# Vector-engine statistics in the first layer: splitting the two layer-norm statistics passes around one shared drain

A Trainium2 kernel in raw Bass, reviewed for correctness before it was run.

## The reference

~~~python
import numpy as np
import jax
import jax.numpy as jnp
def _softmax(x, axis=-1):
    return jax.nn.softmax(x, axis=axis)
def _gelu(x):
    return jax.nn.gelu(x, approximate=True)
def _silu(x):
    return jax.nn.silu(x)
def _sigmoid(x):
    return jax.nn.sigmoid(x)
def _layernorm(x, axis=-1, eps=1e-05):
    m = jnp.mean(x, axis=axis, keepdims=True)
    v = jnp.var(x, axis=axis, keepdims=True)
    return (x - m) / jnp.sqrt(v + eps)
def _scatter_add(tgt, idx, src, axis=0):
    return tgt.at[idx].add(src)
def _segment_sum(src, seg, n):
    return jax.ops.segment_sum(src, seg, n)
kernel_name = 'mk_xattn_ffn_d2_seqx_r8_5345d4'
def setup_inputs(seed: int=0):
    np.random.seed(seed)
    _w = jnp.asarray
    def _rec_inputs():
        import jax
        import jax.numpy as jnp
        _rk = jax.random.key(seed)
        x = -0.0003929 + 0.9999 * jax.random.normal(jax.random.fold_in(_rk, 1), (128, 64, 128), jnp.float32)
        _lenS = 64 - jax.random.randint(jax.random.fold_in(_rk, 7), (128,), 0, max(1, 64 // 4) + 1, jnp.int32)
        _lenS2 = 64 - jax.random.randint(jax.random.fold_in(_rk, 8), (128,), 0, max(1, 64 // 4) + 1, jnp.int32)
        _ctx_1024P = jax.random.normal(jax.random.fold_in(_rk, 11), (128, 16, 128), jnp.float32)
        _ctx_1024c = jax.random.dirichlet(jax.random.fold_in(_rk, 511), 0.3 * jnp.ones((16,), jnp.float32), (128, 64))
        _ctx_1024t = jnp.einsum('bsk,bkd->bsd', _ctx_1024c, _ctx_1024P)
        _ctx_1024t = _ctx_1024t * jax.lax.rsqrt(jnp.mean(jnp.square(_ctx_1024t)) + 1e-12) * 0.953939
        ctx_1024 = 2.81802e-05 + 1.00001 * (_ctx_1024t + 0.3 * jax.random.normal(jax.random.fold_in(_rk, 611), (128, 64, 128), jnp.float32))
        return (x, ctx_1024)
    x, ctx_1024 = _rec_inputs()
    def _L0_xattn_setup():
        import jax, jax.numpy as jnp
        import numpy as np
        import math
        D_MODEL = 128
        N_HEADS = 16
        C = 1
        B, L = (8, 256)
        def _glorot(key, fan):
            lim = np.sqrt(6.0 / (fan + fan)).astype(np.float32)
            return jax.random.uniform(key, (fan, fan), jnp.float32, -lim, lim)
        key = jax.random.key(seed)
        ks = jax.random.split(key, 7)
        queries = jax.random.normal(ks[0], (B, L, D_MODEL), jnp.float32)
        keys = jax.random.normal(ks[1], (B, L, D_MODEL), jnp.float32)
        values = jax.random.normal(ks[2], (B, L, D_MODEL), jnp.float32)
        wq = _glorot(ks[3], D_MODEL)
        wk = _glorot(ks[4], D_MODEL)
        wv = _glorot(ks[5], D_MODEL)
        wo = _glorot(ks[6], D_MODEL)
        return {'queries': queries, 'keys': keys, 'values': values, 'wq': wq, 'wk': wk, 'wv': wv, 'wo': wo}
    _L0_xattn_all = _L0_xattn_setup()
    _L0_xattn_in = {k: v for k, v in _L0_xattn_all.items() if k in ('wq', 'wk', 'wv', 'wo')}
    del _L0_xattn_all
    def _L0_ffn_setup():
        import jax, jax.numpy as jnp
        import numpy as np
        EPS = 1e-05
        def rmsnorm(x):
            return x * jax.lax.rsqrt(jnp.mean(x * x, axis=-1, keepdims=True) + EPS)
        def act_quant(x):
            scale = 127.0 / jnp.clip(jnp.max(jnp.abs(x), axis=-1, keepdims=True), 1e-05)
            q = jnp.clip(jnp.round(x * scale), -128.0, 127.0) / scale
            return x + jax.lax.stop_gradient(q - x)
        def weight_quant(w):
            scale = 1.0 / jnp.clip(jnp.mean(jnp.abs(w)), 1e-05)
            q = jnp.clip(jnp.round(w * scale), -1.0, 1.0) / scale
            return w + jax.lax.stop_gradient(q - w)
        def bitlinear(x, w, b):
            xq = act_quant(rmsnorm(x))
            wq = weight_quant(w)
            return jnp.einsum('bsd,fd->bsf', xq, wq) + b
        key = jax.random.key(seed)
        k0, k1, k2 = jax.random.split(key, 3)
        B, S, D, F = (2, 1024, 128, 512)
        x = jax.random.normal(k0, (B, S, D), dtype=jnp.float32)
        w1 = jax.random.normal(k1, (F, D), dtype=jnp.float32) * (1.0 / np.sqrt(D))
        b1 = jnp.zeros((F,), dtype=jnp.float32)
        w2 = jax.random.normal(k2, (D, F), dtype=jnp.float32) * (1.0 / np.sqrt(F))
        b2 = jnp.zeros((D,), dtype=jnp.float32)
        return {'x': x, 'w1': w1, 'b1': b1, 'w2': w2, 'b2': b2}
    _L0_ffn_all = _L0_ffn_setup()
    _L0_ffn_in = {k: v for k, v in _L0_ffn_all.items() if k in ('w1', 'b1', 'w2', 'b2')}
    del _L0_ffn_all
    def _L1_xattn_setup():
        import jax, jax.numpy as jnp
        import numpy as np
        DIM = 128
        DIM_HEAD = 64
        HEADS = 16
        INNER = DIM_HEAD * HEADS
        EPS = 1e-05
        def layer_norm(x, g, b):
            m = jnp.mean(x, axis=-1, keepdims=True)
            v = jnp.mean(jnp.square(x - m), axis=-1, keepdims=True)
            return (x - m) * jax.lax.rsqrt(v + EPS) * g + b
        key = jax.random.key(seed)
        ks = jax.random.split(key, 8)
        B, N_IMG, N_LAT = (4, 512, 64)
        std = 1.0 / np.sqrt(DIM)
        return {'image_embeds': jax.random.normal(ks[0], (B, N_IMG, DIM), dtype=jnp.float32), 'latents': jax.random.normal(ks[1], (B, N_LAT, DIM), dtype=jnp.float32), 'ln1_g': jnp.ones((DIM,), jnp.float32), 'ln1_b': jnp.zeros((DIM,), jnp.float32), 'ln2_g': jnp.ones((DIM,), jnp.float32), 'ln2_b': jnp.zeros((DIM,), jnp.float32), 'Wq': jax.random.normal(ks[2], (DIM, INNER), dtype=jnp.float32) * std, 'Wkv': jax.random.normal(ks[3], (DIM, 2 * INNER), dtype=jnp.float32) * std, 'Wo': jax.random.normal(ks[4], (INNER, DIM), dtype=jnp.float32) * std}
    _L1_xattn_all = _L1_xattn_setup()
    _L1_xattn_in = {k: v for k, v in _L1_xattn_all.items() if k in ('ln1_g', 'ln1_b', 'ln2_g', 'ln2_b', 'Wq', 'Wkv', 'Wo')}
    del _L1_xattn_all
    def _L1_ffn_setup():
        import jax, jax.numpy as jnp
        import numpy as np
        N_EMBED = 128
        FFN_HIDDEN = 512
        NUM_EXPERTS = 8
        TOP_K = 2
        key = jax.random.key(seed)
        ks = jax.random.split(key, 8)
        d, f, E = (N_EMBED, FFN_HIDDEN, NUM_EXPERTS)
        s_d = 1.0 / np.sqrt(d)
        s_f = 1.0 / np.sqrt(f)
        return {'x': jax.random.normal(ks[0], (2, 256, d), dtype=jnp.float32), 'Wg': jax.random.uniform(ks[1], (d, E), jnp.float32, -s_d, s_d), 'bg': jax.random.uniform(ks[2], (E,), jnp.float32, -s_d, s_d), 'W1': jax.random.uniform(ks[3], (E, d, f), jnp.float32, -s_d, s_d), 'b1': jax.random.uniform(ks[4], (E, f), jnp.float32, -s_d, s_d), 'W2': jax.random.uniform(ks[5], (E, f, d), jnp.float32, -s_f, s_f), 'b2': jax.random.uniform(ks[6], (E, d), jnp.float32, -s_f, s_f)}
    _L1_ffn_all = _L1_ffn_setup()
    _L1_ffn_in = {k: v for k, v in _L1_ffn_all.items() if k in ('Wg', 'bg', 'W1', 'b1', 'W2', 'b2')}
    del _L1_ffn_all
    return {'x': x, 'ctx_1024': ctx_1024, 'L0_xattn_wq': _L0_xattn_in['wq'], 'L0_xattn_wk': _L0_xattn_in['wk'], 'L0_xattn_wv': _L0_xattn_in['wv'], 'L0_xattn_wo': _L0_xattn_in['wo'], 'L0_ffn_w1': _L0_ffn_in['w1'], 'L0_ffn_b1': _L0_ffn_in['b1'], 'L0_ffn_w2': _L0_ffn_in['w2'], 'L0_ffn_b2': _L0_ffn_in['b2'], 'L1_xattn_ln1_g': _L1_xattn_in['ln1_g'], 'L1_xattn_ln1_b': _L1_xattn_in['ln1_b'], 'L1_xattn_ln2_g': _L1_xattn_in['ln2_g'], 'L1_xattn_ln2_b': _L1_xattn_in['ln2_b'], 'L1_xattn_Wq': _L1_xattn_in['Wq'], 'L1_xattn_Wkv': _L1_xattn_in['Wkv'], 'L1_xattn_Wo': _L1_xattn_in['Wo'], 'L1_ffn_Wg': _L1_ffn_in['Wg'], 'L1_ffn_bg': _L1_ffn_in['bg'], 'L1_ffn_W1': _L1_ffn_in['W1'], 'L1_ffn_b1': _L1_ffn_in['b1'], 'L1_ffn_W2': _L1_ffn_in['W2'], 'L1_ffn_b2': _L1_ffn_in['b2']}
def reference(x, ctx_1024, L0_xattn_wq, L0_xattn_wk, L0_xattn_wv, L0_xattn_wo, L0_ffn_w1, L0_ffn_b1, L0_ffn_w2, L0_ffn_b2, L1_xattn_ln1_g, L1_xattn_ln1_b, L1_xattn_ln2_g, L1_xattn_ln2_b, L1_xattn_Wq, L1_xattn_Wkv, L1_xattn_Wo, L1_ffn_Wg, L1_ffn_bg, L1_ffn_W1, L1_ffn_b1, L1_ffn_W2, L1_ffn_b2):
    import jax
    import jax.numpy as jnp
    def _L0_xattn_ref(queries, keys, values, wq, wk, wv, wo):
        import jax, jax.numpy as jnp
        import numpy as np
        import math
        D_MODEL = 128
        N_HEADS = 16
        C = 1
        B, L = (8, 256)
        def _glorot(key, fan):
            lim = np.sqrt(6.0 / (fan + fan)).astype(np.float32)
            return jax.random.uniform(key, (fan, fan), jnp.float32, -lim, lim)
        Bv, Lv, _ = queries.shape
        H = N_HEADS
        Dh = D_MODEL // N_HEADS
        Q = (queries @ wq).reshape(Bv, Lv, H, Dh).transpose(0, 2, 3, 1)
        K = (keys @ wk).reshape(Bv, Lv, H, Dh).transpose(0, 2, 3, 1)
        V = (values @ wv).reshape(Bv, Lv, H, Dh).transpose(0, 2, 3, 1)
        corr = jnp.fft.irfft(jnp.fft.rfft(Q, axis=-1) * jnp.conj(jnp.fft.rfft(K, axis=-1)), n=Lv, axis=-1)
        k_top = int(math.floor(C * math.log(Lv)))
        top_vals, top_idx = jax.lax.top_k(corr, k_top)
        w = jax.nn.softmax(top_vals, axis=-1)
        t = jnp.arange(Dh)
        out = jnp.zeros_like(V)
        for i in range(k_top):
            gather_idx = (t[None, None, :] - top_idx[..., i]) % Dh
            rolled = jnp.take_along_axis(V, gather_idx[..., None], axis=2)
            out = out + w[..., i, None] * rolled
        out = out.transpose(0, 2, 1, 3).reshape(Bv, Lv, D_MODEL)
        return out @ wo
    def _L0_ffn_ref(x, w1, b1, w2, b2):
        import jax, jax.numpy as jnp
        import numpy as np
        EPS = 1e-05
        def rmsnorm(x):
            return x * jax.lax.rsqrt(jnp.mean(x * x, axis=-1, keepdims=True) + EPS)
        def act_quant(x):
            scale = 127.0 / jnp.clip(jnp.max(jnp.abs(x), axis=-1, keepdims=True), 1e-05)
            q = jnp.clip(jnp.round(x * scale), -128.0, 127.0) / scale
            return x + jax.lax.stop_gradient(q - x)
        def weight_quant(w):
            scale = 1.0 / jnp.clip(jnp.mean(jnp.abs(w)), 1e-05)
            q = jnp.clip(jnp.round(w * scale), -1.0, 1.0) / scale
            return w + jax.lax.stop_gradient(q - w)
        def bitlinear(x, w, b):
            xq = act_quant(rmsnorm(x))
            wq = weight_quant(w)
            return jnp.einsum('bsd,fd->bsf', xq, wq) + b
        h = bitlinear(x, w1, b1)
        h = jax.nn.gelu(h, approximate=False)
        return bitlinear(h, w2, b2)
    def _L1_xattn_ref(image_embeds, latents, ln1_g, ln1_b, ln2_g, ln2_b, Wq, Wkv, Wo):
        import jax, jax.numpy as jnp
        import numpy as np
        DIM = 128
        DIM_HEAD = 64
        HEADS = 16
        INNER = DIM_HEAD * HEADS
        EPS = 1e-05
        def layer_norm(x, g, b):
            m = jnp.mean(x, axis=-1, keepdims=True)
            v = jnp.mean(jnp.square(x - m), axis=-1, keepdims=True)
            return (x - m) * jax.lax.rsqrt(v + EPS) * g + b
        B, S_lat, _ = latents.shape
        x = layer_norm(image_embeds, ln1_g, ln1_b)
        l = layer_norm(latents, ln2_g, ln2_b)
        q = l @ Wq
        kv_in = jnp.concatenate([x, l], axis=1)
        kv = kv_in @ Wkv
        k, v = jnp.split(kv, 2, axis=-1)
        def to_heads(t):
            return t.reshape(t.shape[0], t.shape[1], HEADS, DIM_HEAD).transpose(0, 2, 1, 3)
        q, k, v = (to_heads(q), to_heads(k), to_heads(v))
        scale = 1.0 / np.sqrt(np.sqrt(DIM_HEAD))
        w = jnp.einsum('bhqd,bhkd->bhqk', q * scale, k * scale)
        w = jax.nn.softmax(w.astype(jnp.float32), axis=-1).astype(q.dtype)
        out = jnp.einsum('bhqk,bhkd->bhqd', w, v)
        out = out.transpose(0, 2, 1, 3).reshape(B, S_lat, INNER)
        return out @ Wo
    def _L1_ffn_ref(x, Wg, bg, W1, b1, W2, b2):
        import jax, jax.numpy as jnp
        import numpy as np
        N_EMBED = 128
        FFN_HIDDEN = 512
        NUM_EXPERTS = 8
        TOP_K = 2
        gate_scores = jax.nn.softmax(x @ Wg + bg, axis=-1)
        topk_scores, topk_idx = jax.lax.top_k(gate_scores, TOP_K)
        topk_scores = topk_scores / (jnp.sum(topk_scores, axis=-1, keepdims=True) + 1e-08)
        onehot = jax.nn.one_hot(topk_idx, NUM_EXPERTS, dtype=x.dtype)
        combine_w = jnp.einsum('bsk,bske->bse', topk_scores, onehot)
        output = jnp.zeros_like(x)
        for e in range(NUM_EXPERTS):
            h = jax.nn.gelu(x @ W1[e] + b1[e])
            y = h @ W2[e] + b2[e]
            output = output + y * combine_w[..., e:e + 1]
        return output
    x = x + _L0_xattn_ref(_layernorm(x, axis=-1), ctx_1024, ctx_1024, L0_xattn_wq, L0_xattn_wk, L0_xattn_wv, L0_xattn_wo)
    x = x + _L0_ffn_ref(_layernorm(x, axis=-1), L0_ffn_w1, L0_ffn_b1, L0_ffn_w2, L0_ffn_b2)
    x = x + _L1_xattn_ref(ctx_1024, _layernorm(x, axis=-1), L1_xattn_ln1_g, L1_xattn_ln1_b, L1_xattn_ln2_g, L1_xattn_ln2_b, L1_xattn_Wq, L1_xattn_Wkv, L1_xattn_Wo)
    x = x + _L1_ffn_ref(_layernorm(x, axis=-1), L1_ffn_Wg, L1_ffn_bg, L1_ffn_W1, L1_ffn_b1, L1_ffn_W2, L1_ffn_b2)
    return x
_drawn_inputs = setup_inputs
def setup_inputs(seed=0):
    import zlib
    import numpy as np
    out = dict(_drawn_inputs(seed))
    spreads = {'L0_ffn_b1': (0.0, 0.1),
     'L0_ffn_b2': (0.0, 0.1),
     'L1_xattn_ln1_g': (1.0, 0.2),
     'L1_xattn_ln1_b': (0.0, 0.1),
     'L1_xattn_ln2_g': (1.0, 0.2),
     'L1_xattn_ln2_b': (0.0, 0.1)}
    factors = {'L1_ffn_bg': 3.303, 'L1_ffn_b1': 7.459, 'L1_ffn_b2': 5.267}
    for name, (base, spread) in spreads.items():
        noise = np.random.default_rng([zlib.crc32(name.encode()), seed]).standard_normal(out[name].shape)
        drawn = base * np.exp(spread * noise) if base else spread * noise
        out[name] = jnp.asarray(drawn.astype(out[name].dtype))
    for name, factor in factors.items():
        out[name] = (out[name] * factor).astype(out[name].dtype)
    return out
~~~

## The kernel before

This version failed with a data race:

~~~text
RaceCondition: Single-core race (core 0)
WRITE(a_bn) without proper synchronization with prior op READ(a_bn) which is DVE instruction #32, but this WRITE is only synchronized with DVE instructions through #31.
Prior Instruction I-1145 : DVE BNStatsAggregate out=[dt.float32@a_mv_set:[[8, 128], [1, 2]]] in=[dt.float32@a_bn_set:[[24, 128], [1, 6]]] 
Current Instruction I-1150 : DVE BNStats wait:S[a_x_loaded1]>=16 out=[dt.float32@a_bn_set:[[24, 128], [1, 6]]] in=[dt.float32@x_set+512:[[8192, 128], [1, 128]]] 
~~~

Parts that the change does not touch are left out, as marked.

~~~python
import numpy as np
import concourse.bass as bass
from concourse import mybir
from contextlib import ExitStack
F32 = mybir.dt.float32
BF16 = mybir.dt.bfloat16
F16 = mybir.dt.float16
I32 = mybir.dt.int32
U32 = mybir.dt.uint32
ALU = mybir.AluOpType
ACT = mybir.ActivationFunctionType
AX = mybir.AxisListType
P = 128
BATCH, SEQ, D = 128, 64, 128
TILES = BATCH * SEQ // P
GT = 4
GROUPS = TILES // GT
NSEQ = 2 * GT
FF = 512
KB = FF // P
HEADS1 = 16
EXPERTS = 8
TOP = 4
EPS = 1e-5
ROUND = 12582912.0
C_DQ, C_DK, C_INV, C_ID, C_HM, C_IE, C_I8, C_ROW, C_DC = 0, 128, 384, 640, 768, 896, 928, 936, 1000
C_TRI, C_ONE, C_DST, C_IT, C_R0, C_N0 = 1001, 1129, 1257, 1385, 1457, 1465
C_ALL = 1473
# ... lines 29 to 84 left out
def load_weights(nc, s, dram):
# ... lines 86 to 91 left out
    with ExitStack() as ctx:
        sb = lambda name, shape, dt=F32: ctx.enter_context(nc.sbuf_tensor(name, shape, dt))
# ... lines 94 to 200 left out
                src = wq[:] if n < 2 else wkv[:]
                at = 512 * (n if n < 2 else n - 2)
                if n >= 2:
                    pe.wait_ge(pr_tc, n - 1)
                for k in range(4):
                    last = pe.transpose(s.pb[2 + n % 2][:, P * k:P * k + P], src[:, at + P * k:at + P * k + P], s.ident)
                last.then_inc(pr_t, 1)
            pe.wait_ge(pr_tc, 6)
            for n in range(8):
                if n >= 2:
                    pe.wait_ge(pr_mc, n - 1)
                for k in range(4):
                    h = 8 * (n % 4 // 2) + 2 * k + n % 2
                    rows = slice(64 * (h % 2), 64 * (h % 2) + 64)
                    a, b = (wT[rows, 0, h // 2, :], wT[rows, 1, h // 2, :]) if n < 4 else (wT[rows, 2, h // 2, :], wo[rows, h // 2, :])
                    last = pe.matmul(s.pb[4 + n % 2][:, P * k:P * k + P], a, b, start=True, stop=True)
                last.then_inc(pr_m, 1)
def first_layer(nc, s, dram):
    sem = s.sem
    x_loaded = [sem(f"a_x_loaded{n}") for n in range(2)]
    c_loaded = [sem(f"a_c_loaded{n}") for n in range(2)]
    a_names = ("stats xn spec spec_copied qk kk_copied prod corr top ev exp weights mix ct ct_copied vt vt_copied "
               "rows rows_copied mixed mixed_copied out x1")
    b_names = "mv r1 amax scale q qt qt_copied h inverse diagonal gelu sq amax2 scale2 q2 q2t q2t_copied product x2 xb2"
    ma = {n: sem("a_" + n) for n in a_names.split()}
    mb = {n: sem("b_" + n) for n in b_names.split()}
    w_in, w_high, w_split = [sem(n) for n in ("moe_w_in", "moe_w_high", "moe_w_split")]
    with ExitStack() as ctx:
        sb = lambda name, shape, dt=F32: ctx.enter_context(nc.sbuf_tensor(name, shape, dt))
        cs = [sb(f"a_ctx{n}", [P, GT, D]) for n in range(2)]
        xn = [sb(f"a_xn{n}", [P, GT, D]) for n in range(2)]
        spec = [sb(f"a_spec{n}", [P, GT, 3, P]) for n in range(2)]
        kk = [sb(f"a_kk{n}", [P, 4, P]) for n in range(2)]
        prod = [sb(f"a_prod{n}", [P, NSEQ, P]) for n in range(2)]
        mix = [sb(f"a_mix{n}", [P, NSEQ, P]) for n in range(2)]
        ct = sb("a_ctxT", [P, GT * P])
        vt = sb("a_vT", [P, GT * P])
        rows_sb = sb("a_rows", [P, NSEQ, SEQ])
        mixed = sb("a_mixed", [P, NSEQ, SEQ])
        bsa = sb("a_bn", [P, GT, 6])
        mva = sb("a_mv", [P, GT, 2])
        rstd = sb("a_rstd", [P, GT])
        corr = sb("a_corr", [P, NSEQ, SEQ])
        v8 = sb("a_top8", [P, NSEQ, 8])
        ix = sb("a_idx8", [P, NSEQ, 8], U32)
        ev = sb("a_ev", [P, NSEQ, TOP])
        ew = sb("a_ew", [P, NSEQ, TOP])
        wsum = sb("a_wsum", [P, NSEQ])
        roll = sb("a_roll", [P, NSEQ, TOP], I32)
        hit = sb("a_hit", [P, NSEQ * 8, TOP])
        wts = sb("a_weights", [P, NSEQ, 8])
        bst = sb("b_bn", [P, GT, 6])
        mv = sb("b_mv", [P, GT, 2])
        tmp = sb("b_tmp", [P, GT])
        rr = sb("b_rr", [P, GT])
        am = sb("b_amax", [P, GT])
        mx = sb("b_mx", [P, GT])
        qs = sb("b_qs", [P, GT])
        deq = [sb(f"b_deq{n}", [P, GT]) for n in range(2)]
        xc = sb("b_xc", [P, GT, D])
        xr = sb("b_xr", [P, GT, D])
        qb = [sb(f"b_q{n}", [P, GT, D], BF16) for n in range(2)]
        qt = [sb(f"b_qt{n}", [P, GT * P], BF16) for n in range(2)]
        inv = sb("b_inverse", [P, GT])
        diag = sb("b_diagonal", [P, GT, P])
        ge = [sb(f"b_gelu{n}", [P, GT, FF]) for n in range(2)]
        junk = sb("b_junk", [P, 2, FF])
        ssq = sb("b_ssq", [P, GT])
        am2 = sb("b_amax2", [P, GT])
        tmp2 = sb("b_tmp2", [P, GT])
        mx2 = sb("b_mx2", [P, GT])
        qs2 = sb("b_qs2", [P, GT])
        deq2 = [sb(f"b_deq2{n}", [P, GT]) for n in range(2)]
        q2 = [sb(f"b_q2{n}", [P, GT, FF], BF16) for n in range(2)]
        q2t = [sb(f"b_q2t{n}", [P, 2, KB, P], BF16) for n in range(2)]
        stage = sb("moe_stage", [P, 2, FF])
        block = ctx.enter_context(nc.Block())
        SP_B = HB = s.pb[0:2]
        QQ, KK, CORR, MIX, CV, OUTB = s.pb[2:8]
        T2 = [KK[:].bitcast(BF16), QQ[:].bitcast(BF16)]
        QT = KK[:].bitcast(BF16)
        cv = dram["ctx_1024"].rearrange("(t two) s d -> two s t d", two=2)
        xv = dram["x"].rearrange("(t two) s d -> (two s) t d", two=2)
        LO, HI, LAST = 10, 14, GROUPS + 4
        def at(i, k, off):
            v = 2 * i + k + off
            return None if known(i) and not 0 <= v < GROUPS else (v, (k + off) % 2, i + (k + off) // 2)
        @block.sync
        def _(sp):
            slots = s.xs.bitcast(I32)
            size = P * FILL
            starts = list(range(0, XROWS, size))
            for g in range(GROUPS):
                k = g % 2
                if g >= 2:
                    sp.wait_ge(ma["ct"], g - 1)
                sp.dma_start(s.xg(g), xv[:, bass.ts(g, GT), :]).then_inc(x_loaded[k], 16)
                sp.dma_start(cs[k][0:64, :, :], cv[1, :, bass.ts(g, GT), :]).then_inc(c_loaded[k], 16)
                sp.dma_start(cs[k][64:128, :, :], cv[0, :, bass.ts(g, GT), :]).then_inc(c_loaded[k], 16)
                if g >= 2:
                    for row in starts[(g - 2) * len(starts) // 14:(g - 1) * len(starts) // 14]:
                        p = min(P, (XROWS - row) // FILL)
                        sp.dma_start(slots[row:row + p * FILL, :].rearrange("(p f) w -> p f w", f=FILL), s.fill[0:p, :, :]).then_inc(s.slots_filled, 16)
            sp.wait_ge(s.slots_filled, 16 * len(starts))
        @block.gpsimd
        def _(pool):
            def norm(g, k):
                pool.wait_ge(ma["stats"], g + 1)
                pool.tensor_tensor(rstd[:], mva[:, :, 1], s.eps[:, 0:GT], ALU.add)
                pool.drain()
                pool.tensor_tensor(rstd[:], rstd[:], s.mhalf[:, 0:GT], ALU.pow)
                wait(pool, ma["spec"], 4 * (g - 1))
                pool.tensor_tensor(xn[k][:], s.xg(g), rep(mva[:, :, 0], 2, D), ALU.subtract)
                pool.drain()
                pool.tensor_tensor(xn[k][:], xn[k][:], rep(rstd[:], 2, D), ALU.mult).then_inc(ma["xn"], 1)
            def spread(g, k):
                pool.wait_ge(ma["weights"], g + 1)
                wait(pool, ma["rows"], g - 1)
                pool.tensor_tensor(mix[k][:].rearrange("p b (h e) -> p b h e", e=8), rep(wts[:], 2, 16),
                                   rep(s.headmask.rearrange("p (h e) -> p h e", e=8), 1, NSEQ), ALU.mult).then_inc(ma["mix"], 1)
            def diagonal(g):
                pool.wait_ge(mb["inverse"], g + 1)
                wait(pool, mb["h"], 4 * g)
                pool.tensor_tensor(diag[:], rep(s.ident, 1, GT), rep(inv[:], 2, P), ALU.mult).then_inc(mb["diagonal"], 1)
            def row_scale(g, k):
                pool.wait_ge(mb["mv"], g + 1)
                pool.tensor_tensor(tmp[:], mv[:, :, 1], s.one_eps[:, 0:GT], ALU.mult)
                pool.drain()
                pool.tensor_scalar(tmp[:], tmp[:], EPS * EPS, None, ALU.add)
                pool.drain()
                wait(pool, mb["gelu"], 4 * (g - 1))
                pool.tensor_tensor(rr[:], tmp[:], s.mhalf[:, 0:GT], ALU.pow)
                pool.drain()
                pool.wait_ge(mb["amax"], g + 1)
                pool.tensor_tensor(mx[:], am[:], rr[:], ALU.mult)
                pool.drain()
                pool.tensor_scalar(mx[:], mx[:], 1e-5, None, ALU.max).then_inc(mb["r1"], 1)
                pool.drain()
                pool.tensor_scalar(deq[k][:], mx[:], 1.0 / 127.0, None, ALU.mult)
                pool.drain()
                pool.tensor_scalar(deq[k][:], deq[k][:], s.bit_ws[:, 0:1], None, ALU.mult).then_inc(mb["scale"], 1)
            def add_bias(i, k, g):
                if at(i, k, -4):
                    pool.wait_ge(mb["q2"], at(i, k, -4)[0] + 1)
                pool.tensor_tensor(s.xg(g), s.xg(g), rep(s.bit_b2[:], 1, GT), ALU.add).then_inc(mb["xb2"], 1)
            def hidden_scale(g, k):
                pool.wait_ge(mb["sq"], 4 * g + 4)
                pool.tensor_tensor(tmp2[:], ssq[:], s.eps_ff[:, 0:GT], ALU.add)
                pool.drain()
                pool.tensor_scalar(tmp2[:], tmp2[:], 1.0 / FF, None, ALU.mult)
                pool.drain()
                pool.tensor_tensor(tmp2[:], tmp2[:], s.mhalf[:, 0:GT], ALU.pow)
                pool.drain()
                wait(pool, mb["x2"], g - 1)
                pool.wait_ge(mb["amax2"], 4 * g + 4)
                pool.tensor_tensor(mx2[:], am2[:], tmp2[:], ALU.mult)
                pool.drain()
                pool.tensor_scalar(mx2[:], mx2[:], 1e-5, None, ALU.max)
                pool.drain()
                pool.tensor_scalar(deq2[k][:], mx2[:], 1.0 / 127.0, None, ALU.mult)
                pool.drain()
                pool.tensor_scalar(deq2[k][:], deq2[k][:], s.bit_ws[:, 1:2], None, ALU.mult).then_inc(mb["scale2"], 1)
            def split_weights(i, k, e):
                pool.wait_ge(w_high, e + 1)
                for part in range(2):
                    last = pool.tensor_tensor(s.wts[:, 2 * part + 1, FF * e:FF * e + FF], stage[:, part, :], s.wts[:, 2 * part, FF * e:FF * e + FF], ALU.subtract)
                last.then_inc(w_split, 1)
            def step(i, k):
                if a := at(i, k, -1):
                    spread(a[0], a[1])
                if a := at(i, k, -2):
                    row_scale(a[0], a[1])
                if a := at(i, k, -3):
                    add_bias(i, k, a[0])
                if a := at(i, k, 1):
                    norm(a[0], a[1])
                if known(i) and 0 < 2 * i + k <= EXPERTS:
                    split_weights(i, k, 2 * i + k - 1)
                if a := at(i, k, -3):
                    hidden_scale(a[0], a[1])
                if a := at(i, k, -2):
                    diagonal(a[0])
            norm(0, 0)
            walk(pool, 0, LAST, 2, LO, HI, step)
        @block.vector
        def _(dve):
            def stats(g, k, i):
                dve.wait_ge(x_loaded[k], 16 * (i + 1))
                for j in range(GT):
                    dve.bn_stats(bsa[:, j, :], s.xg(g)[:, j, :])
                dve.drain()
                for j in range(GT):
                    last = dve.bn_aggr(mva[:, j, :], bsa[:, j, :])
                last.then_inc(ma["stats"], 1)
            def product(g, k, h):
                dve.wait_ge(ma["kk_copied"], 2 * g + h + 1)
                if h == 0:
                    wait(dve, ma["corr"], g - 1)
                dve.tensor_tensor(prod[k][:, 4 * h:4 * h + 4, :], QQ[:].rearrange("p (b c) -> p b c", b=4), kk[h][:],
                                  ALU.mult).then_inc(ma["prod"], 1)
            def choose(g):
                if known(g):
                    dve.wait_ge(ma["top"], g + 1)
                for b in range(NSEQ):
                    dve.max(v8[:, b, :], corr[:, b, :])
                dve.drain()
                for b in range(NSEQ):
                    dve.max_index(ix[:, b, :], v8[:, b, :], corr[:, b, :])
                dve.tensor_tensor(ev[:], v8[:, :, 0:TOP], v8[:, :, 0:1].broadcast_to([P, NSEQ, TOP]), ALU.subtract).then_inc(ma["ev"], 1)
                dve.drain()
                dve.tensor_scalar(roll[:], ix[:, :, 0:TOP], -1.0, s.chan, ALU.mult, ALU.add)
                dve.drain()
                dve.tensor_scalar(roll[:], roll[:], 7, None, ALU.bitwise_and)
                dve.drain()
                dve.tensor_tensor(hit[:].rearrange("p (b e) i -> p b e i", b=NSEQ), rep(roll[:], 2, 8), rep(s.iota_e, 1, NSEQ), ALU.is_equal)
            def weigh(g):
                dve.wait_ge(ma["exp"], g + 1)
                dve.tensor_reduce(wsum[:], ew[:], AX.X, ALU.add)
                dve.tensor_tensor(hit[:].rearrange("p (b e) i -> p b e i", b=NSEQ), hit[:].rearrange("p (b e) i -> p b e i", b=NSEQ),
                                  rep(ew[:], 2, 8), ALU.mult)
                dve.drain()
                dve.reciprocal(wsum[:], wsum[:])
                wait(dve, ma["mix"], g)
                dve.tensor_reduce(wts[:].rearrange("p b e -> p (b e)"), hit[:], AX.X, ALU.add)
                dve.drain()
                dve.tensor_tensor(wts[:], wts[:], rep(wsum[:], 2, 8), ALU.mult).then_inc(ma["weights"], 1)
            def add_mixed(g):
                dve.wait_ge(ma["out"], g + 1)
                dve.tensor_tensor(s.xg(g), s.xg(g), MIX[:].rearrange("p (j d) -> p j d", j=GT), ALU.add).then_inc(ma["x1"], 1)
            def prepare(g):
                for j in range(GT):
                    dve.bn_stats(bst[:, j, :], s.xg(g)[:, j, :])
                dve.drain()
                for j in range(GT):
                    last = dve.bn_aggr(mv[:, j, :], bst[:, j, :])
                last.then_inc(mb["mv"], 1)
            def centre(g):
                dve.tensor_tensor(xc[:], s.xg(g), mv[:, :, 0:1].broadcast_to([P, GT, D]), ALU.subtract)
                dve.drain()
                dve.tensor_reduce(am[:], xc[:], AX.X, ALU.max, apply_absolute_value=True).then_inc(mb["amax"], 1)
            def quantise(g, k):
                dve.wait_ge(mb["r1"], g + 1)
                dve.reciprocal(qs[:], mx[:])
                dve.drain()
                dve.scalar_tensor_tensor(qs[:], qs[:], 127.0, rr[:], ALU.mult, ALU.mult)
                dve.drain()
                for j in range(GT):
                    dve.tensor_scalar(xr[:, j, :], xc[:, j, :], qs[:, j:j + 1], ROUND, ALU.mult, ALU.add)
                dve.drain()
                wait(dve, mb["qt"], g - 1)
                dve.tensor_scalar(qb[k][:], xr[:], ROUND, None, ALU.subtract).then_inc(mb["q"], 1)
            def add_out(g, k):
                dve.wait_ge(mb["product"], GT * (g + 1))
                dve.wait_ge(mb["xb2"], g + 1)
                for j in range(GT):
                    last = dve.scalar_tensor_tensor(s.xg(g)[:, j, :], OUTB[:, P * j:P * j + P], deq2[k][:, j:j + 1], s.xg(g)[:, j, :], ALU.mult, ALU.add)
                last.then_inc(mb["x2"], 1)
            def hidden(g, k, new):
                for j in range(GT):
                    if new and j == GT - 1:
                        dve.wait_ge(ma["top"], new[0] + 1)
                    dve.wait_ge(mb["gelu"], 4 * g + j + 1)
                    dve.tensor_reduce(am2[:, j:j + 1], ge[k][:, j, :], AX.X, ALU.max, apply_absolute_value=True).then_inc(mb["amax2"], 1)
            def invert(g, k):
                dve.wait_ge(mb["scale"], g + 1)
                dve.reciprocal(inv[:], deq[k][:]).then_inc(mb["inverse"], 1)
            def quantise_hidden(g, k):
                dve.wait_ge(mb["scale2"], g + 1)
                dve.reciprocal(qs2[:], mx2[:])
                dve.drain()
                dve.scalar_tensor_tensor(qs2[:], qs2[:], 127.0, tmp2[:], ALU.mult, ALU.mult)
                dve.drain()
                for j in range(GT):
                    dve.tensor_scalar(ge[k][:, j, :], ge[k][:, j, :], qs2[:, j:j + 1], ROUND, ALU.mult, ALU.add)
                dve.drain()
                wait(dve, mb["q2t"], 2 * (g - 1))
                dve.tensor_scalar(q2[k][:], ge[k][:], ROUND, None, ALU.subtract).then_inc(mb["q2"], 1)
            def step(i, k):
                if a := at(i, k, -1):
                    weigh(a[0])
                if a := at(i, k, -2):
                    prepare(a[0])
                if a := at(i, k, 1):
                    stats(*a)
                if a := at(i, k, 0):
                    product(a[0], a[1], 0)
                dve.drain()
                if a := at(i, k, -2):
                    centre(a[0])
                if a := at(i, k, -4):
                    quantise_hidden(a[0], a[1])
                if a := at(i, k, 0):
                    product(a[0], a[1], 1)
                if a := at(i, k, -2):
                    quantise(a[0], a[1])
                if a := at(i, k, -2):
                    invert(a[0], a[1])
                if a := at(i, k, -3):
                    hidden(a[0], a[1], at(i, k, 0))
                if a := at(i, k, 0):
                    choose(a[0])
                if a := at(i, k, -4):
                    add_out(a[0], a[1])
                if a := at(i, k, -1):
                    add_mixed(a[0])
                dve.drain()
            stats(0, 0, 0)
            walk(dve, 0, LAST, 2, LO, HI, step)
        @block.scalar
        def _(act):
            def load_weights_of(e):
                if e >= 1:
                    act.wait_ge(w_split, e)
                act.dma_start(stage[:, 0, :], dram["L1_ffn_W1"][e, :, :]).then_inc(w_in, 16)
                act.dma_start(stage[:, 1, :].rearrange("p (k d) -> p k d", k=KB), dram["L1_ffn_W2"][e, :, :].rearrange("(k p) d -> p k d", p=P)).then_inc(w_in, 16)
            def high_weights(e):
                act.wait_ge(w_in, 32 * (e + 1))
                for part in range(2):
                    last = act.activation(s.wts[:, 2 * part, FF * e:FF * e + FF], stage[:, part, :], ACT.Copy)
                last.then_inc(w_high, 1)
            def copy_hidden(g, r):
                act.wait_ge(mb["q2t"], 2 * g + r + 1)
                wait(act, mb["product"], 4 * (g - 1) + 2 * r + 2)
                act.activation(q2t[r][:].rearrange("p j k c -> p (j k c)"), T2[r][:, 0:2 * FF], ACT.Copy).then_inc(mb["q2t_copied"], 1)
            def copy_kk(g, h):
                act.wait_ge(ma["qk"], 2 * g + h + 1)
                wait(act, ma["prod"], 2 * g + h - 1)
                act.activation(kk[h][:], KK[:].rearrange("p (b c) -> p b c", b=4), ACT.Copy).then_inc(ma["kk_copied"], 1)
            def gelu(g, k, j):
                act.wait_ge(mb["h"], 4 * g + j + 1)
                if j == 0:
                    wait(act, mb["q2"], g - 1)
                act.activation(ge[k][:, j, :], HB[j % 2][:], ACT.Gelu, scale=deq[k][:, j:j + 1]).then_inc(mb["gelu"], 1)
            def square(g, k, j):
                act.wait_ge(mb["gelu"], 4 * g + j + 1)
                if j == 0:
                    wait(act, mb["scale2"], g)
                act.activation(junk[:, j % 2, :], ge[k][:, j, :], ACT.Square, accum_out=ssq[:, j:j + 1]).then_inc(mb["sq"], 1)
            def step(i, k):
                new, old, b, done = at(i, k, 0), at(i, k, -1), at(i, k, -3), at(i, k, -4)
                if old:
                    act.wait_ge(ma["ev"], old[0] + 1)
                    wait(act, ma["weights"], old[0])
                    act.activation(ew[:], ev[:], ACT.Exp).then_inc(ma["exp"], 1)
                if b:
                    act.wait_ge(mb["qt"], b[0] + 1)
                    wait(act, mb["h"], 4 * (b[0] - 1))
                    act.activation(qt[b[1]][:], QT[:, 0:GT * P], ACT.Copy).then_inc(mb["qt_copied"], 1)
                if new:
                    g = new[0]
                    wait(act, ma["qk"], 2 * (g - 1))
                    for j in range(GT):
                        act.wait_ge(ma["spec"], 4 * g + j + 1)
                        act.activation(spec[k][:, j, :, :], SP_B[j % 2][:, 0:3 * P].rearrange("p (a c) -> p a c", a=3), ACT.Copy).then_inc(ma["spec_copied"], 1)
                if new:
                    copy_kk(g, 0)
                if b:
                    gelu(b[0], b[1], 0)
                    gelu(b[0], b[1], 1)
                    square(b[0], b[1], 0)
                if new:
                    copy_kk(g, 1)
                if b:
                    square(b[0], b[1], 1)
                if old:
                    act.wait_ge(ma["rows"], old[0] + 1)
                    wait(act, ma["mixed"], old[0])
                    act.activation(rows_sb[:].rearrange("p b r -> p (b r)"), MIX[:], ACT.Copy).then_inc(ma["rows_copied"], 1)
                if new:
                    act.wait_ge(ma["ct"], g + 1)
                    wait(act, ma["vt"], g)
                    act.activation(ct[:], CV[:], ACT.Copy).then_inc(ma["ct_copied"], 1)
                if b:
                    gelu(b[0], b[1], 2)
                    square(b[0], b[1], 2)
                if done:
                    copy_hidden(done[0], 0)
                if b:
                    gelu(b[0], b[1], 3)
                if new:
                    act.wait_ge(ma["corr"], g + 1)
                    wait(act, ma["ev"], g)
                    act.activation(corr[:].rearrange("p b l -> p (b l)"), CORR[:], ACT.Copy).then_inc(ma["top"], 1)
                if done:
                    copy_hidden(done[0], 1)
                if b:
                    square(b[0], b[1], 3)
                if known(i) and 0 < 2 * i + k <= EXPERTS:
                    high_weights(2 * i + k - 1)
                if old:
                    act.wait_ge(ma["mixed"], old[0] + 1)
                    wait(act, ma["out"], old[0])
                    act.activation(mixed[:].rearrange("p b r -> p (b r)"), MIX[:], ACT.Copy).then_inc(ma["mixed_copied"], 1)
                if new:
                    act.wait_ge(ma["vt"], g + 1)
                    wait(act, ma["mixed"], g)
                    act.activation(vt[:], CV[:], ACT.Copy).then_inc(ma["vt_copied"], 1)
                if known(i) and 2 * i + k < EXPERTS:
                    load_weights_of(2 * i + k)
            walk(act, 0, LAST, 2, LO, HI, step)
        @block.tensor
        def _(pe):
            wq, wk, wv, wo = (s.w_l0[:, n, :] for n in range(4))
            def turn_rows(i, k, g, p):
                pe.wait_ge(mb["q"], g + 1)
                if at(i, k, -5):
                    pe.wait_ge(mb["q2t_copied"], 2 * at(i, k, -5)[0] + 2)
                if at(i, k, -1):
                    pe.wait_ge(ma["kk_copied"], 2 * at(i, k, -1)[0] + 2)
                for j in range(GT):
                    last = pe.transpose(QT[:, P * j:P * j + P], qb[p][:, j, :], s.ident_b[:])
                last.then_inc(mb["qt"], 1)
            def spectrum(i, k, g):
                pe.wait_ge(ma["xn"], g + 1)
                pe.wait_ge(c_loaded[k], 32 * (i + 1))
                if at(i, k, -4):
                    pe.wait_ge(mb["gelu"], 4 * at(i, k, -4)[0] + 4)
                for j in range(GT):
                    wait(pe, ma["spec_copied"], 4 * g + j - 1)
                    pe.matmul(SP_B[j % 2][:, 0:P], xn[k][:, j, :], s.dft_q, start=True, stop=True)
                    pe.matmul(SP_B[j % 2][:, P:3 * P], cs[k][:, j, :], s.dft_k, start=True, stop=True).then_inc(ma["spec"], 1)
            def project(i, k, g, h):
                if h == 0:
                    wait(pe, ma["prod"], 2 * g)
                    if at(i, k, -5):
                        pe.wait_ge(mb["q2t_copied"], 2 * at(i, k, -5)[0] + 2)
                    if at(i, k, -3):
                        pe.wait_ge(mb["qt_copied"], at(i, k, -3)[0] + 1)
                else:
                    pe.wait_ge(ma["kk_copied"], 2 * g + 1)
                for j in range(GT):
                    if h == 0:
                        pe.wait_ge(ma["spec_copied"], 4 * g + j + 1)
                        pe.matmul(QQ[:, P * j:P * j + P], spec[k][:, j, 0, :], wq, start=True, stop=True)
                    last = pe.matmul(KK[:, P * j:P * j + P], spec[k][:, j, 1 + h, :], wk, start=True, stop=True)
                last.then_inc(ma["qk"], 1)
            def spread_rows(g, k):
                pe.wait_ge(ma["mix"], g + 1)
                wait(pe, ma["x1"], g)
                for b in range(NSEQ):
                    last = pe.matmul(MIX[:, SEQ * b:SEQ * b + SEQ], mix[k][:, b, :], s.row_of, start=True, stop=True)
                last.then_inc(ma["rows"], 1)
            def turn_context(i, k, g):
                wait(pe, ma["vt_copied"], g)
                for j in range(GT):
                    last = pe.transpose(CV[:, P * j:P * j + P], cs[k][:, j, :], s.ident)
                last.then_inc(ma["ct"], 1)
            def values(g):
                pe.wait_ge(ma["ct_copied"], g + 1)
                pe.matmul(CV[:], wv, ct[:], start=True, stop=True).then_inc(ma["vt"], 1)
            def await_values(g):
                pe.wait_ge(ma["rows_copied"], g + 1)
                pe.wait_ge(ma["vt_copied"], g + 1)
            def mix_values(g):
                for j in range(GT):
                    for u in range(2):
                        col, b = P * j + 64 * (1 - u), 2 * j + u
                        for par in range(2):
                            half = slice(64 * par, 64 * par + 64)
                            last = pe.matmul(MIX[half, SEQ * b:SEQ * b + SEQ], vt[half, col:col + 64], rows_sb[half, b, :], start=True, stop=True)
                last.then_inc(ma["mixed"], 1)
            def correlate(g, k):
                pe.wait_ge(ma["prod"], 2 * g + 2)
                wait(pe, ma["top"], g)
                for j in range(GT):
                    pe.matmul(CORR[:, P * j:P * j + P], prod[k][:, j, :], s.dft_inv, start=True, stop=False)
                    last = pe.matmul(CORR[:, P * j:P * j + P], prod[k][:, GT + j, :], s.dft_inv_turned, start=False, stop=True)
                last.then_inc(ma["corr"], 1)
            def project_out(g):
                pe.wait_ge(ma["mixed_copied"], g + 1)
                for j in range(GT):
                    last = pe.matmul(MIX[:, P * j:P * j + P], mixed[:, 2 * j:2 * j + 2, :], wo, start=True, stop=True)
                last.then_inc(ma["out"], 1)
            def expand(i, k, g, p, j):
                if j == 0:
                    pe.wait_ge(mb["qt_copied"], g + 1)
                    if at(i, k, 0):
                        pe.wait_ge(ma["spec_copied"], 4 * at(i, k, 0)[0] + 4)
                wait(pe, mb["gelu"], 4 * g + j - 1)
                pe.matmul(HB[j % 2][:], qt[p][:, P * j:P * j + P], s.bit_w1[:], start=True, stop=False)
                if j == 0:
                    pe.wait_ge(mb["diagonal"], g + 1)
                pe.matmul(HB[j % 2][:], diag[:, j, :], s.bit_b1[:], start=False, stop=True).then_inc(mb["h"], 1)
            def turn_hidden(i, k, g, p, r):
                pe.wait_ge(mb["q2"], g + 1)
                wait(pe, mb["q2t_copied"], 2 * (g - 1) + r + 1)
                if at(i, k, 0):
                    pe.wait_ge(ma["kk_copied"] if r == 0 else ma["prod"], 2 * at(i, k, 0)[0] + 2)
                for j in range(2):
                    for b in range(KB):
                        to = FF * j + P * b
                        last = pe.transpose(T2[r][:, to:to + P], q2[p][:, 2 * r + j, P * b:P * b + P], s.ident_b[:])
                last.then_inc(mb["q2t"], 1)
            def contract(g, r):
                pe.wait_ge(mb["q2t_copied"], 2 * g + r + 1)
                if r == 0:
                    wait(pe, mb["x2"], g)
                for j in range(2):
# ... lines 699 to 741 left out
def cross_attention(nc, s, ctx_in, picks, tab):
# ... lines 743 to 749 left out
    CHUNKS = 4 * TILES
    with ExitStack() as ctx:
        sb = lambda name, shape, dt=F32: ctx.enter_context(nc.sbuf_tensor(name, shape, dt))
# ... lines 753 to 794 left out
        GB, SB = s.pb[0:2], s.pb[2:4]
        PT, OB, KVR, WB = s.pb[4:8]
        KVB = KVR[:].bitcast(F16)
        LOGITS = RANKS = KVR[:, 0:GT * EXPERTS]
# ... lines 799 to 808 left out
        ROUTE_STATS = 14
        ROUTE_RSTD, ROUTE_XN, ROUTE_XT, ROUTE_LOGITS, ROUTE_TOP, ROUTE_INDEX, ROUTE_MASK = 27, 30, 34, 38, 39, 42, 43
        ROUTE_HIGH, ROUTE_LOW, ROUTE_STEP, ROUTE_BASE, ROUTE_POS = 43, 44, 44, 46, 47
        ROUTE_SCATTER = (48, 50, 51, 52, 54, 55, 56, 58)
        FIRST, LO, HI, LAST = -15, 64, 240, CHUNKS + 43
# ... lines 814 to 1144 left out
TSLOT = 256
NTILE = 71
XBUF, YBUF = 12, 6
REGION = BATCH * SEQ
XROWS = EXPERTS * REGION + 8 * TSLOT
ROW = 2 * D + 2
FILL = 8
def attend_and_route(nc, s, ctx_in, out):
# ... lines 1153 to 1158 left out
    with ExitStack() as ctx:
        sb = lambda name, shape, dt=F32: ctx.enter_context(nc.sbuf_tensor(name, shape, dt))
# ... lines 1161 to 1164 left out
        with ExitStack() as ctx2:
            sb2 = lambda name, shape, dt=F32: ctx2.enter_context(nc.sbuf_tensor(name, shape, dt))
            apply_experts(nc, s, m, x_in, y_out, sb2, s.wts, tab, picks, gate)
        with ExitStack() as ctx2:
            sb2 = lambda name, shape, dt=F32: ctx2.enter_context(nc.sbuf_tensor(name, shape, dt))
            combine(nc, s, m, z_in, sb2, gate, out)
def apply_experts(nc, s, m, x_in, y_out, sb, wts, tab, picks, gate):
# ... lines 1172 to 1177 left out
    HB, YB = s.pb[0:4], s.pb[4:6]
    XTB = [s.pb[6][:].bitcast(F16), s.pb[7][:].bitcast(F16)]
# ... lines 1180 to 1332 left out
def build(nc, dram, out):
    s = Shared()
    with ExitStack() as ctx:
        def sb(name, shape, dt=F32):
            return ctx.enter_context(nc.sbuf_tensor(name, shape, dt))
        s.sem = lambda name: ctx.enter_context(nc.semaphore(name))
# ... lines 1339 to 1350 left out
        s.xs = nc.dram_tensor("moe_slots", (XROWS, ROW), F16, kind="Internal").ap()
        s.z = nc.dram_tensor("moe_outputs", (2 * BATCH * SEQ, D), F32, kind="Internal").ap()
# ... lines 1353 to 1375 left out
        s.pb = [ctx.enter_context(nc.psum_tensor(f"bank{n}", [P, 512], F32)) for n in range(8)]
# ... lines 1377 to 1379 left out
_INS = ["x", "ctx_1024", "L0_xattn_wq", "L0_xattn_wk", "L0_xattn_wv", "L0_xattn_wo", "L0_ffn_w1", "L0_ffn_b1", "L0_ffn_w2",
        "L0_ffn_b2", "L1_xattn_ln1_g", "L1_xattn_ln1_b", "L1_xattn_ln2_g", "L1_xattn_ln2_b", "L1_xattn_Wq", "L1_xattn_Wkv",
        "L1_xattn_Wo", "L1_ffn_Wg", "L1_ffn_bg", "L1_ffn_W1", "L1_ffn_b1", "L1_ffn_W2", "L1_ffn_b2"]
def kernel(**inputs):
# ... lines 1384 to 1389 left out
    dram = {name[3:]: nc.dram_tensor(name, a.shape, mybir.dt.from_np(a.dtype), kind="ExternalInput").ap() for name, a in arrays.items()}
    out = nc.dram_tensor("out_x", (BATCH, SEQ, D), F32, kind="ExternalOutput").ap()
# ... lines 1392 to 1395 left out
~~~

## The change

The first-layer pipeline computes two sets of per-row moments on the vector engine in each step: those of the incoming group for attention, and those of an older group for the quantised feed-forward. The change splits each into a `bn_stats` pass and a `bn_aggr` pass. One drain between the passes then serves both groups, and the later drains of the step separate the aggregation from the next step's `bn_stats`. The prologue for group 0 gets its own drains, so `a_bn` is no longer overwritten while an aggregation may still read it.

~~~diff
--- before.py
+++ after.py
@@ -387,9 +387,9 @@
             def stats(g, k, i):
                 dve.wait_ge(x_loaded[k], 16 * (i + 1))
                 for j in range(GT):
                     dve.bn_stats(bsa[:, j, :], s.xg(g)[:, j, :])
-                dve.drain()
+            def next_moments(g):
                 for j in range(GT):
                     last = dve.bn_aggr(mva[:, j, :], bsa[:, j, :])
                 last.then_inc(ma["stats"], 1)
             def product(g, k, h):
@@ -429,9 +429,9 @@
                 dve.tensor_tensor(s.xg(g), s.xg(g), MIX[:].rearrange("p (j d) -> p j d", j=GT), ALU.add).then_inc(ma["x1"], 1)
             def prepare(g):
                 for j in range(GT):
                     dve.bn_stats(bst[:, j, :], s.xg(g)[:, j, :])
-                dve.drain()
+            def moments(g):
                 for j in range(GT):
                     last = dve.bn_aggr(mv[:, j, :], bst[:, j, :])
                 last.then_inc(mb["mv"], 1)
             def centre(g):
@@ -481,8 +481,13 @@
                 if a := at(i, k, -2):
                     prepare(a[0])
                 if a := at(i, k, 1):
                     stats(*a)
+                dve.drain()
+                if a := at(i, k, -2):
+                    moments(a[0])
+                if a := at(i, k, 1):
+                    next_moments(a[0])
                 if a := at(i, k, 0):
                     product(a[0], a[1], 0)
                 dve.drain()
                 if a := at(i, k, -2):
@@ -504,8 +509,11 @@
                 if a := at(i, k, -1):
                     add_mixed(a[0])
                 dve.drain()
             stats(0, 0, 0)
+            dve.drain()
+            next_moments(0)
+            dve.drain()
             walk(dve, 0, LAST, 2, LO, HI, step)
         @block.scalar
         def _(act):
             def load_weights_of(e):
~~~

## The check

The check is the build for the chip, then a run in the instruction-level simulator with its race detector on. The run must end, and the outputs must be finite and agree with the reference within bounds. The ways it can end:

A. it passes
B. a data race: two accesses to the same memory (SBUF, PSUM or DRAM) that nothing orders, a PSUM bank conflict among them
C. a semaphore race: a wait that different increments can meet, or an increment or clear that is not ordered with a wait and can change what the wait sees
D. deadlock or hang: instructions wait on each other for ever, whether the build finds the cycle, the simulator stops, or the run times out
E. NaN or inf turns up in an output or on the way
F. wrong values: finite, but they differ from the reference by more than the check allows
G. a read of memory that was never written or still holds another tile's data, or an access out of bounds
H. the build refuses the kernel: no space, an operand or instruction that the hardware rules do not allow, or a check of the builder such as low-precision accumulation
I. the chip stops the program with an error

## The review, before the run

**The reported race (`a_bn`).** The prologue is now `stats(0, 0, 0)`, drain, `next_moments(0)`, drain. The `bn_stats` of group 1 in step 0 therefore follows a drain after the last reader of `bsa`. Inside a step, `next_moments` is followed by `product(..., 0)`, a drain, and further drains up to the end of the step. The next `bn_stats(bsa)` is safe.

**`b_bn`.** `prepare` writes `bst`, the shared drain follows, and `moments` reads it. The next write comes a step later, behind several drains. Safe.

**`b_mv`.**
- `centre` reads `mv` after the drain that follows `product(..., 0)`.
- The other reader is GpSimd's `row_scale`, which reads `mv[:, :, 1]` and later increments `r1`.
- `quantise` waits `dve.wait_ge(mb["r1"], g + 1)` in the same step, before the next step's `moments` overwrites `mv`. Ordered.

**`a_mv`.** This is a single buffer, `mva = sb("a_mv", [P, GT, 2])`, with no second copy by parity.
- The writer is DVE in `next_moments`.
- The reader is GpSimd in `norm`, first through `mva[:, :, 1]` and later through `rep(mva[:, :, 0], 2, D)`.
- Write to read is ordered by `pool.wait_ge(ma["stats"], g + 1)`.
- Read to next write needs DVE to learn that `norm(g)` has finished.

Trace of the first trip:
1. DVE waits `x_loaded0 >= 16`, runs `bn_stats`, drains, runs `next_moments(0)` and raises `stats` to 1.
2. GpSimd starts `norm(0)`: add eps, drain, `pow`, then the `[128, 4, 128]` subtract that reads the means.
3. DVE enters step (0,0). `at(0,0,-1)` and `at(0,0,-2)` are None, so `weigh` and `prepare` do not run.
4. `stats(1, 1, 0)` waits only `x_loaded1 >= 16`. The sync engine issues that load with no wait, because `g < 2`.
5. DVE drains, which covers DVE alone, and `next_moments(1)` writes `mva`.

Since the block began, DVE has waited on nothing derived from GpSimd. The write for group 1 and the reads for group 0 are unordered. Whichever comes first in the simulator, the later access lacks an edge.

The first DVE wait that implies `xn(0)` is `dve.wait_ge(ma["kk_copied"], 2 * g + h + 1)` in `product(0, 0, 0)`, through spectrum, copy and projection. It stands after `next_moments(1)`.

Steady state has the same gap. In step g, `next_moments(g+1)` must follow `norm(g)`, which GpSimd runs in its step g-1.
- `weigh(g-1)` waits `mix >= g-1`. That is `spread(g-2)`, which precedes `norm(g)` in GpSimd's order.
- The previous step's `r1` and `scale` waits cover `row_scale(g-3)`, also before `norm(g)`.
- The x load waits `ct >= g`, which reaches only group g-1.

The old code had the same hole behind the `a_bn` report, which stopped the run earlier.

**Other points.**
- `stats` still rises once per group and `mv` once per group, so counts are unchanged.
- No new wait is added, and a new cycle is unlikely. `next_moments(1)` can always proceed.
- `xn` is double-buffered, and its reuse waits on `spec`.
- Shapes, operands and arithmetic are unchanged.
- `rstd` on GpSimd is rewritten by `norm(1)` without a drain after the last read in `norm(0)`. This is a second, weaker suspicion, and it comes later because `norm(1)` waits for `stats >= 2`.
- Everything past step 0 was never reached by the previous run and is unproven.

**Least trusted place:** `next_moments` ahead of `product(a[0], a[1], 0)`, with `a_mv` single and no wait on `ma["xn"]`.

Chances: A 5%, B 90%, C 1%, D 1%, E 0.5%, F 1%, G 1%, H 0.5%, I 0%.

Forecast: B

## The result

The version failed with a data race.

~~~text
RaceCondition: Single-core race (core 0)
WRITE(a_mv) without proper synchronization with prior op READ(a_mv) which is Pool instruction #13, but this WRITE is only synchronized with Pool instructions through #11.
Prior Instruction I-391 :  PL TensorTensor wait:S[a_stats]>=1 out=[dt.float32@a_rstd_set:[[4, 128], [1, 4]]] in=[dt.float32@a_mv_set+1:[[8, 128], [2, 4]], dt.float32@eps_set:[[8, 128], [1, 4]]] op=AluOpType.add 
Current Instruction I-1156 : DVE BNStatsAggregate out=[dt.float32@a_mv_set:[[8, 128], [1, 2]]] in=[dt.float32@a_bn_set:[[24, 128], [1, 6]]] 
~~~

## The repair

A later version passed the same check. Against the failing version:

~~~diff
--- before.py
+++ after.py
@@ -476,25 +476,25 @@
                 wait(dve, mb["q2t"], 2 * (g - 1))
                 dve.tensor_scalar(q2[k][:], ge[k][:], ROUND, None, ALU.subtract).then_inc(mb["q2"], 1)
             def step(i, k):
                 if a := at(i, k, -1):
                     weigh(a[0])
                 if a := at(i, k, -2):
                     prepare(a[0])
                 if a := at(i, k, 1):
                     stats(*a)
+                if a := at(i, k, 0):
+                    product(a[0], a[1], 0)
                 dve.drain()
                 if a := at(i, k, -2):
                     moments(a[0])
                 if a := at(i, k, 1):
                     next_moments(a[0])
-                if a := at(i, k, 0):
-                    product(a[0], a[1], 0)
                 dve.drain()
                 if a := at(i, k, -2):
                     centre(a[0])
                 if a := at(i, k, -4):
                     quantise_hidden(a[0], a[1])
                 if a := at(i, k, 0):
                     product(a[0], a[1], 1)
                 if a := at(i, k, -2):
                     quantise(a[0], a[1])
~~~

## Which parts matter

Each of these was run through the same check:

- only the part of the repair at lines 485 to 485 (from `dve.drain()`) of the failing version: read memory that it had not written, or went out of bounds ("RuntimeError: Attempt to read data for sbuf tensor a_prod0 (id: 50) accessed memory that's potentially conflicting with /   - Wo_raw (line 93, ")
- only the part of the repair at lines 490 to 491 (from `if a := at(i, k, 0):`) of the failing version: failed with a data race, as before

## Why

**The fault.** `mva = sb("a_mv", [P, GT, 2])` is one buffer for all groups. DVE writes it in `next_moments`. GpSimd reads it twice in `norm`: the variances in the `ALU.add` against `s.eps`, then the means in the `ALU.subtract`.

The read is ordered after its own write by `pool.wait_ge(ma["stats"], g + 1)`. Nothing orders group 1's write after group 0's read. DVE needs some wait that implies `norm(g)` has finished before it runs `next_moments(g + 1)`, and the printed code of the failing version shows none that implies `norm(0)` before `next_moments(1)`.

**How the message comes about.**
1. The prologue runs `stats(0, 0, 0)`, a drain and `next_moments(0)`. This raises `ma["stats"]` to 1.
2. GpSimd starts `norm(0, 0)`. Its first instruction waits for `a_stats` at 1 and reads `a_mv`. The tool prints exactly that: a TensorTensor add with `wait:S[a_stats]>=1`, reading `a_mv_set+1` and `eps_set`.
3. In the first step, `at(i, k, -1)` and `at(i, k, -2)` give None. DVE therefore goes straight to `stats(1, 1, 0)`, which waits only for `x_loaded[1]`. The sync engine issues that load with no wait, since `g < 2`.
4. `dve.drain()` follows and covers DVE alone. `next_moments(1)` then writes `a_mv`. The reported write has no offset on `a_mv_set`, so it is `j == 0` of an aggregation. It comes after a read that already needed the prologue's aggregation, so it belongs to a later group.

The first DVE wait that implies `norm(0)` is the one on `kk_copied` in `product(0, 0, 0)`. In the failing version it stands after `next_moments`.

The version before the change had the same order, with `stats(*a)` (aggregation included) ahead of `product`. Its run stopped at `a_bn` before reaching this write. The change cured that report and uncovered this one.

**The repair.** It moves `product(a[0], a[1], 0)` ahead of the drain and the two aggregations. `product` waits for `ma["kk_copied"]` at `2 * g + 1`. From there the chain runs:
- `copy_kk(g, 0)` waits for `qk`.
- `project` waits for `spec_copied`, whose copy waits for `spec`.
- `spectrum` does `pe.wait_ge(ma["xn"], g + 1)`.
- `xn` is raised by the last instruction of `norm(g)`. It stands behind a `pool.drain()` that follows both reads of `mva`.

So `next_moments(g + 1)` now follows `norm(g)`. Whenever group `g + 1` exists, group `g` exists, so the wait is never skipped. This is a true ordering and does not merely silence the check.

**The partial runs.** Both halves of the move are needed.
- Deleting the old call alone leaves DVE with no such wait before `next_moments(1)`. It failed with a data race, as before.
- Adding the new call without deleting the old one runs `product(g, k, 0)` twice, and each call raises `ma["prod"]`. In group 0 the count reaches 2 before `product(0, 0, 1)`. `correlate` waits for `2 * g + 2` and then reads `prod[k][:, GT + j, :]`, the half not yet written. That fits the tool's refusal to read `a_prod0`, though the printed message does not name the reading instruction.

If `correlate(0)` is that reader, the second increment comes after `next_moments(1)` in DVE's order. That aggregation then passed without a race report, which supports the added wait as the cure.

**Not settled.** Lines 699 to 741, which hold the PE step order, are left out, and so is `walk`. What synchronises DVE with Pool instructions through #11 is not shown. A new wait for `ma["xn"]` at `g` in front of `next_moments(g)` should also close the hole (not run).

## On a chip

It could do harm. The page "Trainium Architecture — The Big Picture" of the Trainium skill says the engines run independently and that unsynchronised access to the same memory is a real hazard. By the code, if DVE overwrote `mva` before GpSimd's subtract, group 0 would be normalised with group 1's means. Whether the timing on a chip would let this happen is not shown.

## The review in hindsight

The review was right in both letter and place. It named `a_mv` as single, group 1's `next_moments` as the writer and `norm(0)` on GpSimd as the reader.

The deciding step was asking of `mva` not only whether the read waits for the write, but what tells DVE that the read is over. It then listed every DVE wait before `next_moments(1)` and found "Since the block began, DVE has waited on nothing derived from GpSimd". It also picked out `product(a[0], a[1], 0)` as the first place where such a wait occurs, and that call is the one the repair moves.

Its second suspicion, `rstd` rewritten by `norm(1)` with no drain after the last read in `norm(0)`, is ordered by the same wait. In the repaired order `ma["stats"]` reaches 2 only after a wait that implies `xn(0)`, so `norm(1)` follows `norm(0)`. The review listed the two separately and did not make that link. Whether the detector would have reported `rstd` by itself was not run.

## What to carry to other kernels

When a race report on one buffer is cured, check the other buffers in the same producer and consumer chain, because the run stopped at the first report and what came after it was not tested. For each single-copy buffer passed between engines, look for two edges: write before read, and read before the next write. A drain covers only its own engine, so the second edge needs a wait that implies the reader's completion, placed ahead of the overwrite. When a call that also raises a semaphore is moved, keep the number of increments per trip the same.
